# A change to a kernel

A Trainium2 kernel in raw Bass. Each change is traced through the code before it is run; then its result is given, and at the end why.

## The inputs

The reference program's inputs, by name, type and shape:

~~~text
x: float32 [16, 512, 256]
adj: float32 [16, 512, 512]
L0_gnn_W: float32 [256, 256]
L0_gnn_b: float32 [256]
L1_gnn_W1: float32 [256, 256]
L1_gnn_b1: float32 [256]
L1_gnn_W2: float32 [256, 256]
L1_gnn_b2: float32 [256]
L1_gnn_W3: float32 [256, 256]
L1_gnn_b3: float32 [256]
~~~

## The kernel

This version passes the check below.

~~~python
from contextlib import ExitStack
import concourse.bass as bass
from concourse import mybir
ALU = mybir.AluOpType
ACT = mybir.ActivationFunctionType
F32 = mybir.dt.float32
F32R = mybir.dt.float32r
P = 128
RING = 3
DMA = 16
EPS = 1e-5
ONES = 2
H_ROW = 320
WARM = 18
SEAM = 64
def build(nc, xT, x, adjT, adj, w0, w1, w2, w3, b0, b1, b2, b3, out):
    NB = x.shape[0]
    T = x.shape[2]
    F = x.shape[3]
    KF = F // P
    N = T * P
    TURNS = (NB - 1) // RING
    assert NB == TURNS * RING + 1
    with ExitStack() as ctx:
        def sb(name, shape, dt):
            return ctx.enter_context(nc.sbuf_tensor(name, shape, dt))
        def sem(name):
            return ctx.enter_context(nc.semaphore(name))
        xT_raw = sb("xT_raw", [P, T, F], F32)
        x_raw = sb("x_raw", [P, T, F], F32)
        adj_raw = sb("adj_raw", [P, T, N], F32)
        adj_rows = sb("adj_rows", [P, T, N], F32)
        w_raw = sb("w_raw", [P, 4, KF, F], F32)
        b0_all = sb("b0_all", [P, F], F32)
        b3_all = sb("b3_all", [P, F], F32)
        b1_col = sb("b1_col", [P, KF], F32)
        b2_col = sb("b2_col", [P, KF], F32)
        zeros = sb("zeros", [P, F], F32R)
        eps_col = sb("eps_col", [P, 1], F32)
        sqrt_eps = sb("sqrt_eps", [P, 1], F32)
        def pair(name, shape):
            return sb(name + "_hi", shape, F32R), sb(name + "_lo", shape, F32R)
        adj_hi, adj_lo = pair("adj", [P, RING, T, N])
        x1_hi, x1_lo = pair("x1", [P, T, F])
        s2_hi, s2_lo = pair("s2", [P, T, F])
        xT_hi, xT_lo = pair("xT", [P, T, F])
        x2_hi, x2_lo = pair("x2", [P, KF, N])
        x3_hi, x3_lo = pair("x3", [P, KF, N])
        inv_rows = sb("inv_rows", [P, T], F32)
        std1 = sb("std1", [P, T], F32)
        w_hi, w_lo = pair("w", [P, 4, KF, F])
        g_hi, g_lo = pair("g", [P, KF, N])
        s3_hi, s3_lo = pair("s3", [P, T, F])
        h_hi, h_lo = pair("h", [P, T, H_ROW])
        xb = sb("xb", [P, T, F], F32)
        v1 = sb("v1", [P, T, F], F32)
        x1 = sb("x1", [P, T, F], F32)
        x1b = sb("x1b", [P, RING, T, F], F32)
        v2 = sb("v2", [P, T, F], F32)
        y = sb("y", [P, T, F], F32)
        rows = sb("rows", [P, T], F32)
        stats1 = sb("stats1", [P, T, 6], F32)
        stats2 = sb("stats2", [P, T, 6], F32)
        moments1 = sb("moments1", [P, T, 2], F32)
        moments2 = sb("moments2", [P, T, 2], F32)
        std2 = sb("std2", [P, T], F32)
        rstd1 = sb("rstd1", [P, T], F32)
        rstd2 = sb("rstd2", [P, T], F32)
        bank_b = [ctx.enter_context(nc.psum_tensor(f"bank_b{j}", [P, 512], F32)) for j in range(T)]
        bank_a = [ctx.enter_context(nc.psum_tensor(f"bank_a{j}", [P, 512], F32)) for j in range(T)]
        w_loaded = [sem(f"w{n}_loaded") for n in range(4)]
        b_loaded = [sem(f"b{n}_loaded") for n in range(4)]
        xT0_loaded = [sem(f"xT0_half{n}_loaded") for n in range(2)]
        xT_loaded = sem("xT_loaded")
        x_loaded = sem("x_loaded")
        adj_loaded = [sem(f"adj_half{n}_loaded") for n in range(2)]
        adj1_loaded = [sem(f"adj1_half{n}_loaded") for n in range(2)]
        adj0_even_split = sem("adj0_even_split")
        x1_loaded = sem("x1_loaded")
        rows_loaded = sem("rows_loaded")
        rows_ready = sem("rows_ready")
        inv_rows_ready = sem("inv_rows_ready")
        stored = sem("stored")
        eps_set = sem("eps_set")
        zeros_set = sem("zeros_set")
        ones_set = sem("ones_set")
        w_hi_ready = sem("w_hi_ready")
        w_split = sem("w_split")
        w0_hi_ready = sem("w0_hi_ready")
        w0_split = sem("w0_split")
        xT_hi_ready = sem("xT_hi_ready")
        xT_split = sem("xT_split")
        adj_hi_ready = sem("adj_hi_ready")
        adj_split = sem("adj_split")
        xb_ready = sem("xb_ready")
        p0_done = sem("p0_done")
        p1_done = sem("p1_done")
        p2_done = sem("p2_done")
        p3_done = sem("p3_done")
        p4_done = sem("p4_done")
        p5_done = sem("p5_done")
        p6_done = sem("p6_done")
        p7_done = sem("p7_done")
        h_hi_ready = sem("h_hi_ready")
        h_split = sem("h_split")
        inv_ready = sem("inv_ready")
        v1_ready = sem("v1_ready")
        stats1_ready = sem("stats1_ready")
        moments1_ready = sem("moments1_ready")
        std1_ready = sem("std1_ready")
        rstd1_ready = sem("rstd1_ready")
        x1_ready = sem("x1_ready")
        x1b_ready = sem("x1b_ready")
        x1_hi_ready = sem("x1_hi_ready")
        x1_split = sem("x1_split")
        g_hi_ready = sem("g_hi_ready")
        g_split = sem("g_split")
        x2_hi_ready = sem("x2_hi_ready")
        x2_split = sem("x2_split")
        s2_hi_ready = sem("s2_hi_ready")
        s2_split = sem("s2_split")
        x3_hi_ready = sem("x3_hi_ready")
        x3_split = sem("x3_split")
        s3_hi_ready = sem("s3_hi_ready")
        s3_split = sem("s3_split")
        v2_ready = sem("v2_ready")
        stats2_ready = sem("stats2_ready")
        moments2_ready = sem("moments2_ready")
        std2_ready = sem("std2_ready")
        rstd2_ready = sem("rstd2_ready")
        y_ready = sem("y_ready")
        def at(batch, per, n):
            turn, r = batch
            return turn * (RING * per) + (r * per + n)
        def out_of(batch):
            return v1 if batch is LAST else y
        def before(batch, n=1):
            return batch[0], batch[1] - n
        def slot(batch):
            return batch[1] % RING
        FIRST, LAST = (0, 0), (TURNS - 1, RING)
        second = before(FIRST, -1)
        def three_passes(pe, acc, st, mv, start, stop):
            pe.matmul(acc, st[0], mv[0], start=start, stop=False)
            pe.matmul(acc, st[0], mv[1], start=False, stop=False)
            return pe.matmul(acc, st[1], mv[0], start=False, stop=stop)
        adj1_raw = adj_rows
        xT1_raw, x1_raw = y, v2
        s3_last_hi, s3_last_lo = h_hi[:, :, 0:F], h_lo[:, :, 0:F]
        block = ctx.enter_context(nc.Block())
        @block.sync
        def _(sp):
            sp.sem_inc(stored, DMA)
            def half_of(half, n):
                return slice(half * n // 2, (half + 1) * n // 2)
            sp.sem_inc(rows_ready, 2 * T)
            sp.dma_start(w_raw[:, 0, :, :], w0).then_inc(w_loaded[0], DMA)
            for half in range(2):
                tiles = half_of(half, T)
                sp.dma_start(xT_raw[:, tiles, :], xT[0, :, tiles, :]).then_inc(xT0_loaded[half], DMA)
            sp.wait_ge(adj_loaded[1], DMA)
            sp.dma_start(xT1_raw[:, :, :], xT[1]).then_inc(xT_loaded, DMA)
            for half in range(2):
                tiles = half_of(half, T)
                sp.dma_start(adj1_raw[:, tiles, :], adjT[1, :, tiles, :]).then_inc(adj1_loaded[half], DMA)
            sp.dma_start(w_raw[:, 1, :, :], w1).then_inc(w_loaded[1], DMA)
            sp.dma_start(x1_raw[:, :, :], x[1]).then_inc(x1_loaded, DMA)
            sp.dma_start(w_raw[:, 2, :, :], w2).then_inc(w_loaded[2], DMA)
            sp.dma_start(b1_col[:, :], b1).then_inc(b_loaded[1], DMA)
            sp.dma_start(b2_col[:, :], b2).then_inc(b_loaded[2], DMA)
            sp.dma_start(b3_all[:, :], b3.partition_broadcast(P)).then_inc(b_loaded[3], DMA)
            sp.dma_start(w_raw[:, 3, :, :], w3).then_inc(w_loaded[3], DMA)
            def load(i):
                for half in range(2):
                    tiles = half_of(half, T)
                    sp.wait_ge(adj_split, i * T + ((half + 1) * T // 2 - T))
                    sp.dma_start(adj_raw[:, tiles, :], adjT[i, :, tiles, :]).then_inc(adj_loaded[half], DMA)
                sp.wait_ge(xT_split, i * 2)
                sp.dma_start(xT_raw[:, :, :], xT[i]).then_inc(xT_loaded, DMA)
                sp.wait_ge(xb_ready, i * T)
                sp.dma_start(x_raw[:, :, :], x[i]).then_inc(x_loaded, DMA)
                sp.wait_ge(rows_ready, i * T)
                sp.dma_start(adj_rows[:, :, :], adj[i]).then_inc(rows_loaded, DMA)
            with sp.Fori(2, NB) as i:
                load(i)
                sp.wait_ge(y_ready, (i - 1) * T)
                sp.dma_start(out[i - 2], y[:, :, :]).then_inc(stored, DMA)
            sp.wait_ge(y_ready, (NB - 1) * T)
            sp.dma_start(out[NB - 2], y[:, :, :]).then_inc(stored, DMA)
            for j in range(T):
                sp.wait_ge(y_ready, (NB - 1) * T + j + 1)
                sp.dma_start(out[NB - 1, :, j, :], out_of(LAST)[:, j, :]).then_inc(stored, DMA)
            sp.wait_ge(stored, (1 + NB - 1 + T) * DMA)
        @block.tensor
        def _(pe):
            def xw_product(done, bank, st, n, ready):
                for j in range(T):
                    ready(j)
                    for k in range(KF):
                        mm = three_passes(pe, bank[j][:, 0:F], (st[0](k, j), st[1](k, j)),
                                          (w_hi[:, n, k, :], w_lo[:, n, k, :]), k == 0, k == KF - 1)
                    mm.then_inc(done, 1)
            def columns(t):
                return lambda k, j: t[:, k, j * P:(j + 1) * P]
            def seam(bank):
                pe.matmul(bank[:, 0:SEAM], zeros[:, 0:P], zeros[:, 0:SEAM], start=True, stop=True)
            def features(t):
                return lambda k, j: t[:, j, k * P:(k + 1) * P]
            def p0(nxt, reader, read, banks=bank_b):
                def ready(j):
                    if j % (T // 2) == 0:
                        pe.wait_ge(xT_split, at(nxt, 2, j // (T // 2) + 1))
                    if reader is not None:
                        pe.wait_ge(reader, at(read, T, j + 1))
                xw_product(p0_done, banks, (features(xT_hi), features(xT_lo)), 0, ready)
            def warm_up():
                pe.wait_ge(zeros_set, 1)
                for _ in range(WARM):
                    pe.matmul(bank_a[T - 1][:, 0:F], zeros[:, 0:P], zeros[:, :], start=True, stop=True)
            def p0_first():
                for j in range(T):
                    half = j // (T // 2)
                    pe.wait_ge(xT_hi_ready, half + 1)
                    for k in range(KF):
                        pe.matmul(bank_b[j][:, 0:F], features(xT_hi)(k, j), w_hi[:, 0, k, :], start=k == 0, stop=False)
                    pe.wait_ge(w0_split, 1)
                    for k in range(KF):
                        pe.matmul(bank_b[j][:, 0:F], features(xT_hi)(k, j), w_lo[:, 0, k, :], start=False, stop=False)
                    pe.wait_ge(xT_split, half + 1)
                    for k in range(KF):
                        mm = pe.matmul(bank_b[j][:, 0:F], features(xT_lo)(k, j), w_hi[:, 0, k, :],
                                       start=False, stop=k == KF - 1)
                    mm.then_inc(p0_done, 1)
            def p1_first(tiles):
                for k in range(T):
                    pe.wait_ge(h_split, max(k + 1, len(tiles)))
                    if k % 2 == 0:
                        pe.wait_ge(adj0_even_split, k // 2 + 1)
                    else:
                        pe.wait_ge(adj_split, k + 1)
                    for j in tiles:
                        cols = slice(j * P, (j + 1) * P)
                        mm = three_passes(pe, bank_b[j][:, 0:F + ONES],
                                          (adj_hi[:, 0, k, cols], adj_lo[:, 0, k, cols]),
                                          (h_hi[:, k, 0:F + ONES], h_lo[:, k, 0:F + ONES]), k == 0, k == T - 1)
                        if k == T - 1:
                            mm.then_inc(p1_done, 1)
            def p2_first():
                for k in range(T):
                    pe.wait_ge(x1_split, k + 1)
                    for f in range(KF):
                        cols = slice(f * P, (f + 1) * P)
                        mm = three_passes(pe, bank_a[2 + f][:, :], (x1_hi[:, k, cols], x1_lo[:, k, cols]),
                                          (adj_hi[:, 0, k, :], adj_lo[:, 0, k, :]), k == 0, k == T - 1)
                        if k == T - 1:
                            mm.then_inc(p2_done, 1)
            def p1(new, tiles=range(T)):
                pe.wait_ge(h_split, at(new, T, T))
                pe.wait_ge(adj_split, at(new, T, T))
                s = slot(new)
                width = F + ONES if new is second else F
                for j in tiles:
                    if new is second:
                        pe.wait_ge(v1_ready, j + 1)
                    cols = slice(j * P, (j + 1) * P)
                    for k in range(T):
                        mm = three_passes(pe, bank_b[j][:, 0:width],
                                          (adj_hi[:, s, k, cols], adj_lo[:, s, k, cols]),
                                          (h_hi[:, k, 0:width], h_lo[:, k, 0:width]), k == 0, k == T - 1)
                    mm.then_inc(p1_done, 1)
            def adj_product_T(batch, done, banks, st, split):
                s = slot(batch)
                for f in range(KF):
                    cols = slice(f * P, (f + 1) * P)
                    for k in range(T):
                        if f == 0:
                            pe.wait_ge(split, at(batch, T, k + 1))
                        mm = three_passes(pe, banks[f][:, :], (st[0][:, k, cols], st[1][:, k, cols]),
                                          (adj_hi[:, s, k, :], adj_lo[:, s, k, :]), k == 0, k == T - 1)
                    mm.then_inc(done, 1)
            def p2(new):
                adj_product_T(new, p2_done, bank_a[2:4], (x1_hi, x1_lo), x1_split)
            def p3(new):
                pe.wait_ge(g_split, at(new, KF, KF))
                for f in range(KF):
                    cols = slice(f * P, (f + 1) * P)
                    for k in range(KF):
                        mm = three_passes(pe, bank_a[f][:, :], (w_hi[:, 1, k, cols], w_lo[:, 1, k, cols]),
                                          (g_hi[:, k, :], g_lo[:, k, :]), k == 0, k == KF - 1)
                    mm.then_inc(p3_done, 1)
            def p4(old):
                pe.wait_ge(x2_split, at(old, KF, KF))
                xw_product(p4_done, bank_a, (columns(x2_hi), columns(x2_lo)), 2, lambda j: None)
            def p5(old):
                adj_product_T(old, p5_done, bank_a[0:2], (s2_hi, s2_lo), s2_split)
            def p6(old, reader, read):
                def ready(j):
                    pe.wait_ge(reader, at(read, T, j + 1))
                    if j == 0:
                        seam(bank_b[0])
                pe.wait_ge(x3_split, at(old, KF, KF))
                xw_product(p6_done, bank_b, (columns(x3_hi), columns(x3_lo)), 3, ready)
            def p6_last(old):
                for k in range(KF):
                    pe.wait_ge(x3_split, at(LAST, KF, k + 1))
                    for j in range(T):
                        cols = slice(j * P, (j + 1) * P)
                        if k == 0 and j < T // 2:
                            pe.wait_ge(v2_ready, at(old, T, j + 1))
                        mm = three_passes(pe, bank_b[j][:, 0:F], (x3_hi[:, k, cols], x3_lo[:, k, cols]),
                                          (w_hi[:, 3, k, :], w_lo[:, 3, k, :]), k == 0, k == KF - 1)
                        if k == KF - 1:
                            mm.then_inc(p6_done, 1)
            def p7(old, tiles=range(T), banks=bank_b):
                pe.wait_ge(s3_split, at(old, T, T))
                hi, lo = (s3_last_hi, s3_last_lo) if old is LAST else (s3_hi, s3_lo)
                s = slot(old)
                for j in tiles:
                    cols = slice(j * P, (j + 1) * P)
                    for k in range(T):
                        mm = three_passes(pe, banks[j][:, 0:F],
                                          (adj_hi[:, s, k, cols], adj_lo[:, s, k, cols]),
                                          (hi[:, k, :], lo[:, k, :]), k == 0, k == T - 1)
                    mm.then_inc(p7_done, 1)
            def step(new):
                old, nxt = before(new), before(new, -1)
                p5(old)
                p2(new)
                p6(old, v1_ready, new)
                p3(new)
                p7(old)
                p0(nxt, v2_ready, old)
                p4(new)
                p1(nxt)
            warm_up()
            pe.wait_ge(w0_hi_ready, 1)
            p0_first()
            pe.wait_ge(ones_set, 2 * T)
            p1_first(range(0, T // 2))
            p1_first(range(T // 2, T))
            p0(second, None, None, bank_a)
            p1(second, range(0, 1))
            p2_first()
            p1(second, range(1, 2))
            pe.wait_ge(w_split, 1)
            p3(FIRST)
            p1(second, range(2, 3))
            pe.wait_ge(w_split, 3)
            p4(FIRST)
            p1(second, range(3, T))
            with pe.Fori(0, TURNS - 1) as turn:
                for r in range(1, RING + 1):
                    step((turn, r))
            for r in range(1, RING):
                step((TURNS - 1, r))
            old = before(LAST)
            p5(old)
            p2(LAST)
            p6(old, v1_ready, LAST)
            p3(LAST)
            p7(old, range(0, 2))
            p4(LAST)
            p5(LAST)
            p7(old, range(2, 3), bank_a)
            p6_last(old)
            p7(old, range(3, T), bank_a)
            p7(LAST)
        @block.scalar
        def _(act):
            def copy_hi(dst, src):
                return act.activation(dst, src, ACT.Copy)
            def split_w(n):
                act.wait_ge(w_loaded[n], DMA)
                copy_hi(w_hi[:, n, :, :], w_raw[:, n, :, :]).then_inc(w_hi_ready, 1)
            def split_xT(nxt, half):
                tiles = slice(half * T // 2, (half + 1) * T // 2)
                if nxt is FIRST:
                    act.wait_ge(xT0_loaded[half], DMA)
                else:
                    act.wait_ge(xT_loaded, at(nxt, DMA, 0))
                    act.wait_ge(p0_done, at(nxt, T, 0))
                raw = xT1_raw if nxt is second else xT_raw
                copy_hi(xT_hi[:, tiles, :], raw[:, tiles, :]).then_inc(xT_hi_ready, 1)
            def split_adj(nxt, k):
                if k % (T // 2) == 0:
                    if nxt is FIRST:
                        act.wait_ge(adj_loaded[k // (T // 2)], DMA)
                    elif nxt is second:
                        act.wait_ge(adj1_loaded[k // (T // 2)], DMA)
                    else:
                        act.wait_ge(adj_loaded[k // (T // 2)], at(nxt, DMA, 0))
                raw = adj1_raw if nxt is second else adj_raw
                copy_hi(adj_hi[:, slot(nxt), k, :], raw[:, k, :]).then_inc(adj_hi_ready, 1)
            def row_sum(nxt, j):
                if j == 0:
                    act.wait_ge(rows_loaded, at(nxt, DMA, -DMA))
                act.activation(adj_rows[:, j, :], adj_rows[:, j, :], ACT.Copy,
                               accum_out=rows[:, j:j + 1]).then_inc(rows_ready, 1)
            def h(new, banks=bank_b, tiles=range(T)):
                for j in tiles:
                    act.wait_ge(p0_done, at(new, T, j + 1))
                    copy_hi(h_hi[:, j, 0:F], banks[j][:, 0:F]).then_inc(h_hi_ready, 1)
            def s2(old):
                for j in range(T):
                    act.wait_ge(p4_done, at(old, T, j + 1))
                    copy_hi(s2_hi[:, j, :], bank_a[j][:, 0:F]).then_inc(s2_hi_ready, 1)
            def s3(old):
                hi = s3_last_hi if old is LAST else s3_hi
                for j in range(T):
                    act.wait_ge(p6_done, at(old, T, j + 1))
                    copy_hi(hi[:, j, :], bank_b[j][:, 0:F]).then_inc(s3_hi_ready, 1)
            def std_1(new, j):
                act.wait_ge(moments1_ready, at(new, T, j + 1))
                act.activation(std1[:, j:j + 1], moments1[:, j, 1:2], ACT.Sqrt,
                               bias=eps_col[:, :]).then_inc(std1_ready, 1)
            def x1_split_hi(new, j):
                act.wait_ge(x1_ready, at(new, T, j + 1))
                copy_hi(x1_hi[:, j, :], x1[:, j, :]).then_inc(x1_hi_ready, 1)
            def norm1(new, ahead, turns=range(T + 1)):
                for j in turns:
                    if j < T:
                        std_1(new, j)
                    if j >= 1:
                        x1_split_hi(new, j - 1)
                        if ahead is not None:
                            split_adj(ahead, j - 1)
            def g(new, f):
                act.wait_ge(p2_done, at(new, KF, f + 1))
                copy_hi(g_hi[:, f, :], bank_a[2 + f][:, :]).then_inc(g_hi_ready, 1)
            def relu_split(done, batch, f, bias, hi, ready):
                act.wait_ge(done, at(batch, KF, f + 1))
                act.activation(hi[:, f, :], bank_a[f][:, :], ACT.Relu, bias=bias[:, f:f + 1])
                act.activation(bank_a[f][:, :], bank_a[f][:, :], ACT.Relu,
                               bias=bias[:, f:f + 1]).then_inc(ready, 1)
            def x2(new, f):
                if f == 0 and new is not FIRST:
                    act.wait_ge(x3_split, at(before(new), KF, KF))
                relu_split(p3_done, new, f, b1_col, x2_hi, x2_hi_ready)
            def x3(old, f):
                if f == 0:
                    act.wait_ge(x2_split, at(old, KF, KF))
                relu_split(p5_done, old, f, b2_col, x3_hi, x3_hi_ready)
            def norm2(old, tiles=range(T), nxt=None):
                for j in tiles:
                    act.wait_ge(moments2_ready, at(old, T, j + 1))
                    act.activation(std2[:, j:j + 1], moments2[:, j, 1:2], ACT.Sqrt,
                                   bias=eps_col[:, :]).then_inc(std2_ready, 1)
                    if nxt is not None:
                        row_sum(nxt, j)
            def step(new, last=False, ahead=True):
                old, nxt = before(new), before(new, -1)
                x3(old, 0)
                x3(old, 1)
                g(new, 0)
                if not last:
                    split_xT(nxt, 0)
                    split_xT(nxt, 1)
                g(new, 1)
                s3(old)
                x2(new, 0)
                x2(new, 1)
                if not last:
                    norm2(old, nxt=nxt)
                    h(nxt)
                    s2(new)
                    norm1(nxt, before(new, -2) if ahead else None)
            act.wait_ge(eps_set, 1)
            act.activation(sqrt_eps[:, :], eps_col[:, :], ACT.Sqrt)
            for half in range(2):
                tiles = slice(half * T // 2, (half + 1) * T // 2)
                act.dma_start(adj_raw[:, tiles, :], adjT[0, :, tiles, :]).then_inc(adj_loaded[half], DMA)
            act.dma_start(x_raw[:, :, :], x[0]).then_inc(x_loaded, DMA)
            act.dma_start(b0_all[:, :], b0.partition_broadcast(P)).then_inc(b_loaded[0], DMA)
            split_xT(FIRST, 0)
            split_xT(FIRST, 1)
            split_adj(FIRST, 0)
            h(FIRST, tiles=range(0, 1))
            split_adj(FIRST, 1)
            h(FIRST, tiles=range(1, 3))
            split_adj(FIRST, 2)
            h(FIRST, tiles=range(3, T))
            split_adj(FIRST, 3)
            split_xT(second, 0)
            split_xT(second, 1)
            norm1(FIRST, None, range(0, 1))
            for k in range(T):
                split_adj(second, k)
            norm1(FIRST, None, range(1, 2))
            h(second, bank_a)
            norm1(FIRST, None, range(2, 3))
            split_w(1)
            norm1(FIRST, None, range(3, T + 1))
            norm1(second, None, range(0, 1))
            g(FIRST, 0)
            g(FIRST, 1)
            split_w(2)
            split_w(3)
            act.wait_ge(b_loaded[1], DMA)
            act.wait_ge(b_loaded[2], DMA)
            x2(FIRST, 0)
            x2(FIRST, 1)
            third = before(second, -1)
            norm1(second, third, range(1, 2))
            s2(FIRST)
            norm1(second, third, range(2, T + 1))
            with act.Fori(0, TURNS - 1) as turn:
                for r in range(1, RING + 1):
                    step((turn, r))
            for r in range(1, RING + 1):
                step((TURNS - 1, r), last=r == RING, ahead=r < RING - 1)
            norm2(before(LAST), range(0, 2))
            s2(LAST)
            x3(LAST, 0)
            x3(LAST, 1)
            norm2(before(LAST), range(2, 3))
            s3(LAST)
            norm2(before(LAST), range(3, T))
            norm2(LAST)
        @block.vector
        def _(dve):
            def sub_hi(lo, full, hi):
                return dve.tensor_tensor(lo, full, hi.bitcast(F32), ALU.subtract)
            def split_xT(nxt, half):
                tiles = slice(half * T // 2, (half + 1) * T // 2)
                dve.wait_ge(xT_hi_ready, at(nxt, 2, half + 1))
                raw = xT1_raw if nxt is second else xT_raw
                sub_hi(xT_lo[:, tiles, :], raw[:, tiles, :], xT_hi[:, tiles, :]).then_inc(xT_split, 1)
            def split_adj0(k):
                dve.wait_ge(adj_hi_ready, k + 1)
                sub_hi(adj_lo[:, 0, k, :], adj_raw[:, k, :], adj_hi[:, 0, k, :]).then_inc(adj_split, 2)
            def h(new, banks=bank_b, tiles=range(T)):
                for j in tiles:
                    dve.wait_ge(h_hi_ready, at(new, T, j + 1))
                    sub_hi(h_lo[:, j, 0:F], banks[j][:, 0:F], h_hi[:, j, 0:F]).then_inc(h_split, 1)
            def s2(old):
                for j in range(T):
                    dve.wait_ge(s2_hi_ready, at(old, T, j + 1))
                    sub_hi(s2_lo[:, j, :], bank_a[j][:, 0:F], s2_hi[:, j, :]).then_inc(s2_split, 1)
            def s3(old):
                hi, lo = (s3_last_hi, s3_last_lo) if old is LAST else (s3_hi, s3_lo)
                for j in range(T):
                    dve.wait_ge(s3_hi_ready, at(old, T, j + 1))
                    sub_hi(lo[:, j, :], bank_b[j][:, 0:F], hi[:, j, :]).then_inc(s3_split, 1)
            def norm1(new, turns=range(T + 2)):
                from_columns = new is FIRST or new is second
                for j in turns:
                    a, b, c = j, j - 1, j - 2
                    if a == 0 and not from_columns:
                        dve.wait_ge(rows_ready, at(new, T, T))
                        dve.reciprocal(inv_rows[:, :], rows[:, :]).then_inc(inv_rows_ready, 1)
                    if a < T:
                        dve.wait_ge(p1_done, at(new, T, a + 1))
                        if from_columns:
                            dve.reciprocal(inv_rows[:, a:a + 1], bank_b[a][:, F:F + 1]).then_inc(inv_ready, 1)
                    if 0 <= b < T:
                        dve.wait_ge(std1_ready, at(new, T, b + 1))
                        dve.reciprocal(rstd1[:, b:b + 1], std1[:, b:b + 1]).then_inc(rstd1_ready, 1)
                    if a < T:
                        dve.wait_ge(xb_ready, at(new, T, a + 1))
                        if from_columns:
                            dve.wait_ge(inv_ready, at(new, T, a + 1))
                        elif a == 0:
                            dve.wait_ge(inv_rows_ready, at(new, 1, -1))
                        dve.scalar_tensor_tensor(v1[:, a, :], bank_b[a][:, 0:F], inv_rows[:, a:a + 1], xb[:, a, :],
                                                 ALU.mult, ALU.add).then_inc(v1_ready, 1)
                    if 0 <= b < T:
                        if new is not FIRST:
                            dve.wait_ge(x1b_ready, at(new, T, b + 1 - T))
                        dve.wait_ge(rstd1_ready, at(new, T, b + 1))
                        dve.tensor_scalar(x1[:, b, :], v1[:, b, :], moments1[:, b, 0:1], rstd1[:, b:b + 1],
                                          ALU.subtract, ALU.mult).then_inc(x1_ready, 1)
                    if a < T:
                        dve.wait_ge(v1_ready, at(new, T, a + 1))
                        dve.bn_stats(stats1[:, a, :], v1[:, a, :]).then_inc(stats1_ready, 1)
                    if 0 <= c < T:
                        dve.wait_ge(x1_hi_ready, at(new, T, c + 1))
                        sub_hi(x1_lo[:, c, :], x1[:, c, :], x1_hi[:, c, :]).then_inc(x1_split, 1)
                    if a < T:
                        dve.wait_ge(eps_set, 1)
                        dve.wait_ge(stats1_ready, at(new, T, a + 1))
                        dve.bn_aggr(moments1[:, a, :], stats1[:, a, :]).then_inc(moments1_ready, 1)
            def g(new, f):
                dve.wait_ge(g_hi_ready, at(new, KF, f + 1))
                sub_hi(g_lo[:, f, :], bank_a[2 + f][:, :], g_hi[:, f, :]).then_inc(g_split, 1)
            def x2(new, f):
                dve.wait_ge(x2_hi_ready, at(new, KF, f + 1))
                sub_hi(x2_lo[:, f, :], bank_a[f][:, :], x2_hi[:, f, :]).then_inc(x2_split, 1)
            def x3(old, f):
                dve.wait_ge(x3_hi_ready, at(old, KF, f + 1))
                sub_hi(x3_lo[:, f, :], bank_a[f][:, :], x3_hi[:, f, :]).then_inc(x3_split, 1)
            def norm2(old, turns=range(T + 1), banks=bank_b):
                for j in turns:
                    a, b = j, j - 1
                    if a == 0:
                        dve.wait_ge(x1b_ready, at(old, T, T))
                    if a < T:
                        dve.wait_ge(p7_done, at(old, T, a + 1))
                        dve.tensor_tensor(v2[:, a, :], banks[a][:, 0:F], x1b[:, slot(old), a, :],
                                          ALU.add).then_inc(v2_ready, 1)
                    if b >= 0:
                        dve.wait_ge(std2_ready, at(old, T, b + 1))
                        dve.reciprocal(rstd2[:, b:b + 1], std2[:, b:b + 1]).then_inc(rstd2_ready, 1)
                    if a < T:
                        dve.wait_ge(v2_ready, at(old, T, a + 1))
                        dve.bn_stats(stats2[:, a, :], v2[:, a, :]).then_inc(stats2_ready, 1)
                    if b >= 0:
                        if b == 0 and old is not LAST:
                            dve.wait_ge(stored, at(old, DMA, DMA))
                        dve.wait_ge(rstd2_ready, at(old, T, b + 1))
                        dve.tensor_scalar(out_of(old)[:, b, :], v2[:, b, :], moments2[:, b, 0:1], rstd2[:, b:b + 1],
                                          ALU.subtract, ALU.mult).then_inc(y_ready, 1)
                    if a < T:
                        dve.wait_ge(eps_set, 1)
                        dve.wait_ge(stats2_ready, at(old, T, a + 1))
                        dve.bn_aggr(moments2[:, a, :], stats2[:, a, :]).then_inc(moments2_ready, 1)
            def step(new, last=False):
                old, nxt = before(new), before(new, -1)
                x3(old, 0)
                x3(old, 1)
                g(new, 0)
                g(new, 1)
                s3(old)
                x2(new, 0)
                x2(new, 1)
                if not last:
                    norm2(old)
                    h(nxt)
                    s2(new)
                    norm1(nxt)
            dve.memset(zeros[:, :].bitcast(F32), 0.0).then_inc(zeros_set, 1)
            dve.memset(eps_col[:, :], EPS).then_inc(eps_set, 1)
            for j in range(T):
                dve.memset(h_hi[:, j, F:F + ONES].bitcast(F32), 1.0).then_inc(ones_set, 1)
                dve.memset(h_lo[:, j, F:F + ONES].bitcast(F32), 0.0).then_inc(ones_set, 1)
            dve.wait_ge(w_loaded[0], DMA)
            dve.tensor_copy(w_hi[:, 0, :, :], w_raw[:, 0, :, :]).then_inc(w0_hi_ready, 1)
            dve.wait_ge(w0_hi_ready, 1)
            sub_hi(w_lo[:, 0, :, :], w_raw[:, 0, :, :], w_hi[:, 0, :, :]).then_inc(w0_split, 1)
            split_xT(FIRST, 0)
            split_xT(FIRST, 1)
            h(FIRST, tiles=range(0, 2))
            split_adj0(1)
            h(FIRST, tiles=range(2, T))
            split_adj0(3)
            norm1(FIRST, range(0, 1))
            split_xT(second, 0)
            split_xT(second, 1)
            norm1(FIRST, range(1, 2))
            h(second, bank_a)
            norm1(FIRST, range(2, T + 2))
            norm1(second, range(0, 1))
            g(FIRST, 0)
            g(FIRST, 1)
            norm1(second, range(1, 2))
            x2(FIRST, 0)
            x2(FIRST, 1)
            norm1(second, range(2, 3))
            s2(FIRST)
            norm1(second, range(3, T + 2))
            with dve.Fori(0, TURNS - 1) as turn:
                for r in range(1, RING + 1):
                    step((turn, r))
            for r in range(1, RING + 1):
                step((TURNS - 1, r), last=r == RING)
            norm2(before(LAST), range(0, 2))
            s2(LAST)
            x3(LAST, 0)
            x3(LAST, 1)
            norm2(before(LAST), range(2, 3), bank_a)
            s3(LAST)
            norm2(before(LAST), range(3, T + 1), bank_a)
            norm2(LAST)
        @block.gpsimd
        def _(pool):
            def add_b0(batch):
                if batch is FIRST:
                    pool.wait_ge(x_loaded, DMA)
                elif batch is second:
                    pool.wait_ge(x1_loaded, DMA)
                else:
                    pool.wait_ge(x_loaded, at(batch, DMA, 0))
                raw = x1_raw if batch is second else x_raw
                for j in range(T):
                    if batch is not FIRST:
                        pool.wait_ge(v1_ready, at(batch, T, j + 1 - T))
                    pool.tensor_tensor(xb[:, j, :], raw[:, j, :], b0_all[:, :], ALU.add).then_inc(xb_ready, 1)
            def add_b3(batch):
                for j in range(T):
                    pool.wait_ge(x1_ready, at(batch, T, j + 1))
                    pool.tensor_tensor(x1b[:, slot(batch), j, :], x1[:, j, :], b3_all[:, :],
                                       ALU.add).then_inc(x1b_ready, 1)
            def split_w(n):
                pool.wait_ge(w_hi_ready, n)
                pool.tensor_tensor(w_lo[:, n, :, :], w_raw[:, n, :, :], w_hi[:, n, :, :].bitcast(F32),
                                   ALU.subtract).then_inc(w_split, 1)
            def split_adj(nxt):
                s = slot(nxt)
                raw = adj1_raw if nxt is second else adj_raw
                for k in range(T):
                    pool.wait_ge(adj_hi_ready, at(nxt, T, k + 1))
                    pool.tensor_tensor(adj_lo[:, s, k, :], raw[:, k, :], adj_hi[:, s, k, :].bitcast(F32),
                                       ALU.subtract).then_inc(adj_split, 1)
            def split_xT(nxt):
                for half in range(2):
                    tiles = slice(half * T // 2, (half + 1) * T // 2)
                    pool.wait_ge(xT_hi_ready, at(nxt, 2, half + 1))
                    pool.tensor_tensor(xT_lo[:, tiles, :], xT_raw[:, tiles, :], xT_hi[:, tiles, :].bitcast(F32),
                                       ALU.subtract).then_inc(xT_split, 1)
            def step(new):
                nxt = before(new, -1)
                pool.wait_ge(x1_split, at(new, T, T))
                split_adj(nxt)
                split_xT(nxt)
                add_b0(nxt)
                add_b3(new)
            for k in range(0, T, 2):
                pool.wait_ge(adj_hi_ready, k + 1)
                pool.tensor_tensor(adj_lo[:, 0, k, :], adj_raw[:, k, :], adj_hi[:, 0, k, :].bitcast(F32),
                                   ALU.subtract).then_inc(adj0_even_split, 1)
            pool.wait_ge(b_loaded[0], DMA)
            add_b0(FIRST)
            pool.wait_ge(adj_split, T)
            split_adj(second)
            add_b0(second)
            split_w(1)
            pool.wait_ge(b_loaded[3], DMA)
            add_b3(FIRST)
            split_w(2)
            split_w(3)
            pool.wait_ge(xT_split, 2 * 2)
            pool.wait_ge(adj_split, 2 * T)
            with pool.Fori(0, TURNS - 1) as turn:
                for r in range(1, RING + 1):
                    step((turn, r))
            for r in range(1, RING):
                step((TURNS - 1, r))
            add_b3(LAST)
def kernel(**inputs):
    import numpy as np
    import concourse.bacc as bacc
    from concourse.bass_utils import run_bass_kernel_spmd
    x = np.asarray(inputs["x"])
    adj = np.asarray(inputs["adj"])
    NB, N, F = x.shape
    T, KF = N // P, F // P
    arrays = {
        "xT": x.reshape(NB, P, T, KF, P).transpose(0, 4, 2, 3, 1).reshape(NB, P, T, F),
        "x": x.reshape(NB, P, T, F),
        "adjT": adj.reshape(NB, P, T, P, T).transpose(0, 3, 4, 2, 1).reshape(NB, P, T, N),
        "adj": adj.reshape(NB, P, T, N),
    }
    for n, name in enumerate(("L0_gnn_W", "L1_gnn_W1", "L1_gnn_W2", "L1_gnn_W3")):
        arrays[f"w{n}"] = np.asarray(inputs[name]).reshape(KF, P, F).transpose(1, 0, 2)
    arrays["b0"] = np.asarray(inputs["L0_gnn_b"])
    arrays["b1"] = np.asarray(inputs["L1_gnn_b1"]).reshape(KF, P).T
    arrays["b2"] = np.asarray(inputs["L1_gnn_b2"]).reshape(KF, P).T
    arrays["b3"] = np.asarray(inputs["L1_gnn_b3"])
    arrays = {f"in_{k}": np.ascontiguousarray(a) for k, a in arrays.items()}
    nc = bacc.Bacc("TRN2", target_bir_lowering=False, num_devices=1)
    args = [nc.dram_tensor(k, a.shape, mybir.dt.from_np(a.dtype), kind="ExternalInput").ap()
            for k, a in arrays.items()]
    y = nc.dram_tensor("out_y", (NB, P, T, F), F32, kind="ExternalOutput").ap()
    build(nc, *args, y)
    r = run_bass_kernel_spmd(nc, [arrays], core_ids=[0])
    return r.results[0]["out_y"].reshape(NB, N, F)
~~~

## The check

Each version is built for the chip and then run in the instruction-level simulator with its race detector on. The run must end, and the outputs must be finite and agree with the reference within bounds. A version can fail by a data race, a semaphore race, a deadlock, NaN or inf, wrong values, a read of memory that it has not written, or a refusal by the build. The simulator fills memory that was never written with NaN and refuses most reads of bytes that still belong to an earlier tile.

## Change 1, to the kernel above

~~~diff
--- before.py
+++ after.py
@@ -296,8 +296,6 @@
             def p6(old, reader, read):
                 def ready(j):
                     pe.wait_ge(reader, at(read, T, j + 1))
-                    if j == 0:
-                        seam(bank_b[0])
                 pe.wait_ge(x3_split, at(old, KF, KF))
                 xw_product(p6_done, bank_b, (columns(x3_hi), columns(x3_lo)), 3, ready)
             def p6_last(old):
@@ -348,6 +346,7 @@
             pe.wait_ge(w_split, 3)
             p4(FIRST)
             p1(second, range(3, T))
+            seam(bank_a[0])
             with pe.Fori(0, TURNS - 1) as turn:
                 for r in range(1, RING + 1):
                     step((turn, r))
~~~

### Trace

1. Hunk by hunk.
   - Hunk 1: `p6` no longer calls `seam(bank_b[0])` at j == 0. `seam` writes zeros to columns 0:64 of a bank, with `start=True, stop=True`. It increments nothing and waits on nothing.
   - Hunk 2: one `seam(bank_a[0])` is added on the PE queue, after `p1(second, range(3, T))` and before the `Fori`. It reads `zeros` and writes `bank_a[0][:, 0:64]`. No semaphore, pool or shape changes.

2. Sizes. A whole bank row of 512 takes N columns, so T = 4. `bank_a[2:4]` and `bank_a[0:2]` hold KF banks each, so KF = 2 and F = 256. RING = 3, FIRST = (0, 0), second = (0, 1).

3. Removed seam: did anything depend on it? `ready(0)` still runs `pe.wait_ge(reader, at(read, T, j + 1))`, so for `step((0, 1))` the PE waits for v1_ready >= 5 before touching bank_b[0]. v1 is the last reader of that bank's p1 result. With `from_columns`, the reciprocal of column F:F+1 comes before it, and v1 waits on `inv_ready`. The first real p6 matmul then has k == 0 and `start=True`. The Trainium skill's PSUM page says that such a matmul clears the written-bits of the whole 2 KiB bank on the quadrants it writes and overwrites its output, so columns 0:256 need no earlier zeros. Columns 256:258, left by second's wider p1, are not read by s3, which takes `bank_b[j][:, 0:F]`. No wait left with the block. Hunk 1 is harmless on the first trip, on later trips and in the tail.

4. New seam, operands. `seam` is defined in the same tensor function before its call. `zeros` is F32R, [128, 256], memset by `dve.memset(zeros[:, :].bitcast(F32), 0.0).then_inc(zeros_set, 1)`, and `warm_up` waits zeros_set >= 1 at the head of this queue. The 64 fp32 columns fit in one bank, and `warm_up` uses the same form of operands. The instruction is legal and its inputs are written.

5. New seam, target: what does bank_a[0] hold at that point? The PE order is p3(FIRST), p1(second, 2), `pe.wait_ge(w_split, 3)`, p4(FIRST), p1(second, 3), seam. `xw_product(p4_done, bank_a, ...)` puts p4 tile j in bank_a[j][:, 0:256], so bank_a[0] holds tile 0 of FIRST's p4 product. p4_done goes 1, 2, 3, 4.

6. Who reads it? ACT's s2(FIRST) has `act.wait_ge(p4_done, at(old, T, j + 1))`, that is >= 1 for j = 0, then `copy_hi(s2_hi[:, j, :], bank_a[j][:, 0:F])`. DVE waits s2_hi_ready >= 1 and reads the same columns again in `sub_hi(s2_lo[:, j, :], bank_a[j][:, 0:F], ...)`, incrementing s2_split. Columns 0:64 are in both reads.

7. Is the seam ordered after those reads? After p4 the PE meets only the waits of `p1(second, range(3, T))`: h_split >= 8, adj_split >= 8 and, since `new is second`, v1_ready >= 4.
   - h_split reaches 8 by `h(second, bank_a)`, early in the DVE queue.
   - adj_split reaches 8 from second's adjacency split.
   - v1_ready 4 comes from FIRST's last v1, inside `norm1(FIRST, range(2, T + 2))`.
   
   All three come before `s2(FIRST)` in the DVE queue, and none depends on ACT's s2 copy. Nothing on the PE between p4 and the seam waits on s2_hi_ready or s2_split.

8. Does timing or another chain close it? In the passing code the next PE write to bank_a[0] is p5(FIRST) in the first step, and `adj_product_T` does `pe.wait_ge(split, at(batch, T, k + 1))`, s2_split >= 1, before its first matmul. The seam stands before that wait. p4_done orders p4's write before the reads; it does not order the reads before the seam. DVE reaches its s2 only after `norm1(second, range(2, 3))`, which itself waits on std1 results from ACT, so its read can easily follow the seam. Then the low part would be zeros minus s2_hi in 64 columns, cancelling the value. The PSUM page also makes a PE write and an ACT or DVE read in the same bank and quadrant a collision when they overlap.

9. Remaining places. The seam does not hold up any engine, so no deadlock follows. It increments nothing, so no semaphore count shifts. In the loop, p5 overwrites bank_a[0] with `start=True` after its wait.

10. Weighing. The unordered pair (PE write of bank_a[0][:, 0:64] against ACT's and DVE's s2 reads) exists on every schedule, so the race detector should report it. Wrong values in s2_lo are only a consequence on schedules where a read comes late. The forecast is a data race on bank_a[0].

Verdict before the run: it fails with a data race (chance of passing: 3 in 100).

### Result

The version failed with a data race.

~~~text
PsumBankConflict: PSUM bank conflict (core 0): PE WRITE(bank_a0) and the earlier Activation READ(bank_a0) both use PSUM bank 4, partitions 0-31, and nothing orders them: the earlier instruction is Activation instruction #47 and engine PE is only synchronized with Activation instructions through #43.
Prior Instruction I-2093 : ACT Activation wait:S[p4_done]>=1 out=[dt.float32r@s2_hi_set:[[1024, 128], [1, 256]]] in=[dt.float32@bank_a0_set:[[512, 128], [1, 256]], 0, 1, 0] func=ActivationFunctionType.Copy  update:S[s2_hi_ready]++1
Current Instruction I-403 :  PE Matmult out=[dt.float32@bank_a0_set:[[512, 128], [1, 64]]] in=[dt.float32r@zeros_set:[[256, 128], [1, 64]], dt.float32r@zeros_set:[[256, 128], [1, 128]]] start_tensor_calc=True stop_tensor_calc=True tile_size=(128, 128) tile_position=(0, 0) 
~~~

## Trying a fix

Steps 6 to 8 found this: Activation #47, I-2093, is s2(FIRST)'s tile 0 copy, the PE is synchronized only through #43, and I-403 is the seam. The repair must order the seam after both s2 reads; `s2_split` >= 1 covers DVE's and, through `s2_hi_ready`, ACT's.

~~~diff
--- before.py
+++ after.py
@@ -347,4 +347,5 @@
             p4(FIRST)
             p1(second, range(3, T))
+            pe.wait_ge(s2_split, 1)
             seam(bank_a[0])
             with pe.Fori(0, TURNS - 1) as turn:
~~~

The new wait puts the seam behind tile 0's copy and subtraction. p5(FIRST) already opens the loop with the same wait, and s2(FIRST) needs only PE work queued before the seam, so no deadlock should arise. Counts stay unchanged, and p5 overwrites the zeros with `start=True`. The small remaining risk is that the removed p6 seam hid a second fault; its `v1_ready` wait is still there. Chance of passing: 94 in 100.

The patched version passed the check.

The run confirms that the wait orders the seam after both reads, without a deadlock; the patched version was not run on a chip. It cures the fault. The seam stays before the loop, and all that is given up is its freedom to run ahead of the s2 split of tile 0, where p5(FIRST) would wait next anyway. Hunk 1 passed only together with the repaired seam; no run tested it alone.

## Why change 1 failed

A PE write to a PSUM bank has to follow the last read of what the bank held. That order comes only from a PE wait on something raised after that read. Before the change, `seam(bank_b[0])` stood behind `pe.wait_ge(reader, at(read, T, j + 1))`, and the next write to bank_a[0] after p4(FIRST) was p5's, behind its own s2_split wait.

A run on a chip could go wrong. The PSUM page says that a PE write and an ACT or DVE read overlapping in one bank and quadrant raise an error and mostly give wrong read data.

The trace in hindsight. The forecast of a data race on bank_a[0] was right. Step 7 decided it: no wait between p4 and the seam covers the s2 reads.

Step 7 has one false line: "All three come before `s2(FIRST)` in the DVE queue". adj_split reaches 4 from `split_adj0`'s two increments of 2 on DVE, but its 5 to 8 come from Pool's `split_adj(second)`. Only h_split and v1_ready come from the DVE queue. The conclusion holds, since Pool's increments do not wait on s2 either.

The failing run settles the ACT half of the pair. The message does not name the DVE read, but that read waits for ACT's copy through `s2_hi_ready`, so it is unordered with the seam too. The cancelled values of step 8 stay likely, not shown by a run. Hunk 1, closed in step 3, also stands in the patched version.

To carry over. When a PSUM write is moved to another bank or point, list that bank's pending readers and find, on the writer's queue ahead of it, waits that cover each of them: on what the reader increments, or on something raised only after that read. The producer's done semaphore orders only the other direction.
